# A change to a kernel

A Trainium2 kernel in raw Bass. Each change is traced through the code before it is run; then its result is given, and at the end why.

## The inputs

From the reference program:

~~~python
kernel_name = 'mk_adj_resnorm_d1_adj_r2_ecdd06'
_drawn_inputs = setup_inputs
def setup_inputs(seed: int=0):
    np.random.seed(seed)
    _w = jnp.asarray
    def _rec_inputs():
        import jax
        import jax.numpy as jnp
        _gk = jax.random.key(seed)
        x = 7.22e-05 + 1 * jax.random.normal(jax.random.fold_in(_gk, 1), (4096, 512), jnp.float32)
        _w = (1.0 + jnp.arange(4096, dtype=jnp.float32)) ** (-0.5)
        _w = _w / _w.mean()
        _pij = jnp.clip(0.000488281 * _w[:, None] * _w[None, :], 0.0, 1.0)
        _a = jax.random.uniform(jax.random.fold_in(_gk, 2), (4096, 4096)) < _pij
        _af = _a.astype(jnp.float32)
        adj = _af
        return (x, adj)
    x, adj = _rec_inputs()
    def _L0_gnn_setup():
        import jax, jax.numpy as jnp
        import numpy as np
        N = 4096
        D = 512
        key = jax.random.key(seed)
        ks = jax.random.split(key, 13)
        w_scale = 1.0 / np.sqrt(D)
        inp = {'query': jax.random.normal(ks[0], (N, D), dtype=jnp.float32), 'key': jax.random.normal(ks[1], (N, D), dtype=jnp.float32), 'value': jax.random.normal(ks[2], (N, D), dtype=jnp.float32), 'adj_matrix': jax.random.randint(ks[3], (N, N), 0, 2).astype(jnp.float32), 'Wq': jax.random.normal(ks[4], (D, D), dtype=jnp.float32) * w_scale, 'bq': jax.random.normal(ks[5], (D,), dtype=jnp.float32) * 0.01, 'Wk': jax.random.normal(ks[6], (D, D), dtype=jnp.float32) * w_scale, 'bk': jax.random.normal(ks[7], (D,), dtype=jnp.float32) * 0.01, 'Wv': jax.random.normal(ks[8], (D, D), dtype=jnp.float32) * w_scale, 'bv': jax.random.normal(ks[9], (D,), dtype=jnp.float32) * 0.01, 'Wm': jax.random.normal(ks[10], (D, D), dtype=jnp.float32) * w_scale, 'bm': jax.random.normal(ks[11], (D,), dtype=jnp.float32) * 0.01}
        return inp
    _L0_gnn_all = _L0_gnn_setup()
    _L0_gnn_in = {k: v for k, v in _L0_gnn_all.items() if k in ('key', 'value', 'Wq', 'bq', 'Wk', 'bk', 'Wv', 'bv', 'Wm', 'bm')}
    del _L0_gnn_all
    return {'x': x, 'adj': adj, 'L0_gnn_key': _L0_gnn_in['key'], 'L0_gnn_value': _L0_gnn_in['value'], 'L0_gnn_Wq': _L0_gnn_in['Wq'], 'L0_gnn_bq': _L0_gnn_in['bq'], 'L0_gnn_Wk': _L0_gnn_in['Wk'], 'L0_gnn_bk': _L0_gnn_in['bk'], 'L0_gnn_Wv': _L0_gnn_in['Wv'], 'L0_gnn_bv': _L0_gnn_in['bv'], 'L0_gnn_Wm': _L0_gnn_in['Wm'], 'L0_gnn_bm': _L0_gnn_in['bm']}
def setup_inputs(seed=0):
    import zlib
    import numpy as np
    out = dict(_drawn_inputs(seed))
    spreads = {}
    factors = {'L0_gnn_bq': 61.364, 'L0_gnn_bk': 64.0, 'L0_gnn_bv': 6.99, 'L0_gnn_bm': 6.509}
    for name, (base, spread) in spreads.items():
        noise = np.random.default_rng([zlib.crc32(name.encode()), seed]).standard_normal(out[name].shape)
        drawn = base * np.exp(spread * noise) if base else spread * noise
        out[name] = jnp.asarray(drawn.astype(out[name].dtype))
    for name, factor in factors.items():
        out[name] = (out[name] * factor).astype(out[name].dtype)
    return out
~~~

## The kernel

This version passes the check below. Parts that the changes do not touch are left out, as marked.

~~~python
from contextlib import ExitStack, contextmanager
import concourse.bass as bass
from concourse import mybir
F32 = mybir.dt.float32
BF16 = mybir.dt.bfloat16
I32 = mybir.dt.int32
ALU = mybir.AluOpType
ACT = mybir.ActivationFunctionType
AX_X = mybir.AxisListType.X
P = 128
N = 4096
D = 512
DC = D // P
T = 36
R = 114
# ... lines 16 to 20 left out
CH = 2
# ... lines 22 to 25 left out
NB = N // 512
QBL = T // 4
BT = 9
LB = T // BT
CELLS = BT * G8
LIST = 48
PASSES = LIST // 8
# ... lines 33 to 44 stand in the diff
TINY = 1e-5
C_ID = 0
# ... lines 47 to 49 left out
C_SUMS = C_SEL + BT
# ... lines 51 to 59 left out
def build(nc, adj_tiles, adj_cols, key, valueT, x, xT, wq, wk, wv, wmT, bm, consts, table, out):
    with ExitStack() as ctx:
        def sb(name, shape, dt=F32):
            return ctx.enter_context(nc.sbuf_tensor(name, shape, dt))
        def sem(name):
            return ctx.enter_context(nc.semaphore(name))
        bank = [ctx.enter_context(nc.psum_tensor(f"bank{i}", [P, 512], F32)) for i in range(8)]
        cst = sb("cst", [P, C_ALL])
        ident = cst[:, C_ID:C_ID + P]
# ... lines 69 to 72 left out
        tile_select = cst[0:CELLS, C_SEL:C_SEL + BT]
        ident16 = sb("ident16", [P, P], BF16)
        ones = sb("ones", [P, P])
        M = sb("M", [P, DC, D])
        w_row = sb("w_row", [P, D])
# ... lines 78 to 84 stand in the diff
        cell_need = sb("cell_need", [CELLS, LB])
        lead = sb("lead", [CELLS, 2])
        bit = sb("bit", [CELLS, SHIFTS])
        no_bit = sb("no_bit", [CELLS, SHIFTS])
        first_slot = sb("first_slot", [CELLS, 1], I32)
        digit = sb("digit", [CELLS, SHIFTS], I32)
# ... lines 91 to 106 left out
        any_ = sb("any", [P, K4, T, G8], BF16)
        O = big[:, :].rearrange("p (t d) -> p t d", t=T)
# ... lines 109 to 120 stand in the diff
        size = sb("size", [P, SLOTS])
        probT = sb("probT", [P, CH * R])
        keyT_flat = keyT[:, :, :].rearrange("p a k -> p (a k)")
        at_beta, at_rest = (keyT_flat[:, i * 512:(i + 1) * 512].rearrange("p (e k) -> p e k", e=DC) for i in range(2))
        bm_row = score[0:1, 0:D]
        adj_flat = adj_g[:, :, :, :].rearrange("p b c k -> p (b c k)")
# ... lines 127 to 129 left out
        v_out = [qT[:, 1, :, :], y_buf[:, DC:2 * DC, :], qT[:, 0, :, :]]
        G = y_buf[:, 0:DC, :]
# ... lines 132 to 149 left out
        index_now = sb("index_now", [P, 2 * CH], I32)
# ... lines 151 to 157 left out
        weights_in = sem("weights_in")
        weights2_in = [sem(f"weights2_in{i}") for i in range(DC)]
# ... lines 160 to 175 stand in the diff
        spare_sb = sem("spare_sb")
        wide_bias_sb = sem("wide_bias_sb")
# ... lines 178 to 181 left out
        wide_sum_sb = sem("wide_sum_sb")
        v_ps = sem("v_ps")
        v_sb = sem("v_sb")
        v_stored = [sem(f"v_stored{i}") for i in range(VS)]
# ... lines 186 to 196 left out
        bits_sb = sem("bits_sb")
        shifted = sem("shifted")
# ... lines 199 to 205 stand in the diff
        q_ps = sem("q_ps")
        q_sb = sem("q_sb")
        c_sb = sem("c_sb")
        keyT_ps = sem("keyT_ps")
        keyT_sb = sem("keyT_sb")
        adjT_ps = sem("adjT_ps")
# ... lines 212 to 223 left out
        pv_ps = sem("pv_ps")
# ... lines 225 to 240 left out
        g_xT_in = sem("g_xT_in")
        g_q_ps = sem("g_q_ps")
# ... lines 243 to 249 stand in the diff
        g_adjT_sb = sem("g_adjT_sb")
        g_score_ps = sem("g_score_ps")
# ... lines 252 to 273 left out
        out_tiles = out.rearrange("(t r) d -> t r d", r=P)
        table_blocks = table.rearrange("(b k r) d -> b r k d", k=4, r=P)
# ... lines 276 to 283 stand in the diff
        QUNITS = QBL * DC
        AHEAD = DC + 1
        LAST_QUERY = QUNITS - 1 - AHEAD
        V_SLOT = (0, 1, 2, 0, 1, 2, 0, 1)
        V_USES = [V_SLOT.count(i) for i in range(VS)]
        def one_tile(ap, t):
            return ap[bass.ds(t, 1)].rearrange("a p d -> p (a d)")
        def wait_apart(eng, s, value):
            eng.wait_ge(s, value)
            eng.sem_inc(passed, 1)
        def trees_of(i):
            return TREES[i] if i < len(TREES) else []
        def list_step(i):
            for b, at in LIST_AT.items():
                if at <= i <= at + PASSES + 1:
                    return b, i - at
            return None, None
        def sqrt_of(i):
# ... lines 302 to 314 stand in the diff
                eng.wait_ge(rounds_ready, 1)
                n = eng.value_load(rounds_i[0:1, 0:1], min_val=0, max_val=MAXR)
# ... lines 317 to 321 left out
        def _(sp):
            def load_xT(nb):
                sp.wait_ge(q_ps, DC * (nb - 1))
                sp.dma_start(col_buf[nb % 2][:, :, 0:QR], xT[nb]).then_inc(cols_in[nb % 2], 16)
            def load_x(t):
                if t >= XB:
                    sp.wait_ge(y_sb, t - XB + 1)
                sp.dma_start(x_buf[:, t % XB, :], x_tiles[t]).then_inc(x_in[t % XB], 16)
            def store(t):
                sp.wait_ge(fin_sb, t + 1)
                sp.dma_start(out_tiles[t], y_buf[:, t % YB, :]).then_inc(stored[t % YB], 16)
            for e in range(DC):
                sp.dma_start(v_left[:, e, :], wv[e * P:(e + 1) * P, :]).then_inc(weights2_in[e], 16)
            sp.dma_start(cst[:, :], consts).then_inc(cst_in, 16)
            sp.dma_start(bm_row, bm).then_inc(bm_in, 16)
            sp.dma_start(w_left, wq.rearrange("(e p) d -> p e d", p=P)).then_inc(weights_in, 16)
# ... lines 338 to 346 stand in the diff
                if i % 4 == 0 and i // 4 + 2 < QBL:
                    load_xT(i // 4 + 2)
                if i >= 1 and i + XB - 1 < T:
                    load_x(i + XB - 1)
            sp.wait_ge(last_sb, 1)
            sp.dma_start(out_tiles[T - 1][:, HD:D], y_buf[:, (T - 1) % YB, HD:D]).then_inc(stored[(T - 1) % YB], 16)
            sp.wait_ge(rounds_ready, 1)
            rounds = sp.value_load(rounds_i[0:1, 0:1], min_val=0, max_val=MAXR)
            for i in range(YB):
                sp.wait_ge(stored[i], 16 * (len(range(i, T, YB)) + (i == (T - 1) % YB)))
            sp.sem_inc(again, 1)
            with overflow(sp, rounds) as n:
                with sp.Fori(0, n) as r:
                    with sp.Fori(0, QBL) as nb:
                        wait_apart(sp, g_q_sb, (r * QBL + nb) * DC + 1)
                        sp.dma_start(g_xT, xT[bass.ds(nb, 1)].rearrange("a p d n -> p (a d) n")).then_inc(g_xT_in, 16)
                sp.wait_ge(g_p_all, 2)
                with sp.Fori(0, T) as t:
                    sp.dma_start(y_buf[:, 0, :], one_tile(x_tiles, t)).then_inc(g_x_in, 16)
                    wait_apart(sp, g_fin, t + 1)
                    sp.dma_start(one_tile(out_tiles, t), y_buf[:, 1, :]).then_inc(g_stored, 16)
# ... lines 368 to 415 stand in the diff
            for t, units in ((2, 1), (3, 2), (4, 4), (5, 6), (6, 8), (7, 10), (8, 12)):
                pool.wait_ge(v_ps, units)
                load_adj(t)
            pool.wait_ge(prep_ps, DC + 2)
            load_adj(9)
# ... lines 421 to 451 stand in the diff
                    with pool.Fori(0, QBL) as nb:
                        block_no = r * QBL + nb
                        for j in range(4):
                            it = block_no * 4 + j
                            if j == 0:
                                wait_apart(pool, g_index, r * (2 * CH * LB) + 2 * CH * LB)
                            wait_apart(pool, g_pv_ps, it + 1)
# ... lines 459 to 461 left out
                            wait_apart(pool, g_copied, it + 1)
                            for c in range(CH):
                                pool.indirect_dma_start(
                                    adj_g[:, 0, c, :], None, adj_cols,
                                    bass.IndirectOffsetOnAxis(index_now[:, CH + c:CH + c + 1], 0),
# ... lines 467 to 476 stand in the diff
            def value_rows(t):
                nb, k = t // DC, t % DC
                if t == 0:
                    pe.wait_ge(prep_sb, DC)
                if k == 0:
                    pe.wait_ge(cols_in[nb % 2], 16 * (nb // 2 + 1))
# ... lines 483 to 487 left out
                mm.then_inc(v_ps, 1)
            def project(u, ps, first=0, last=DC - 1):
                nb, a = u // DC, u % DC
                if a == 0 and first == 0:
                    pe.wait_ge(cols_in[nb % 2], 16 * ((NB + nb) // 2 + 1))
# ... lines 493 to 497 left out
            def lists(b):
                pe.wait_ge(any_sb, (b + 1) * BT)
                if b > 2:
                    pe.wait_ge(index_ready, b * (2 * CH))
                for k in range(K4):
                    mm = nc.tensor.matmul(list_bank(b)[0:CELLS, k * P:(k + 1) * P],
                                          any_[:, k, b * BT:(b + 1) * BT, :].rearrange("p t g -> p (t g)"),
                                          ident16[:, :], start=True, stop=True)
                mm.then_inc(list_ps, 1)
# ... lines 507 to 510 left out
            def spread_slots(b):
                pe.wait_ge(shifted, (b + 1) * (2 * SHIFTS))
                for c in range(CH):
                    mm = nc.tensor.matmul(slot_bank(b)[:, c * BT:(c + 1) * BT], dense[0][:, c * P:(c + 1) * P],
                                          tile_select, start=True, stop=True)
                mm.then_inc(spread_ps, 1)
# ... lines 517 to 544 left out
            for t in range(3 * DC, UNITS):
                value_rows(t)
                if t == 14:
                    pe.wait_ge(prep_sb, 2 * DC + 1)
                    lists(0)
                if t == 16:
                    sum_counts(0)
# ... lines 552 to 591 stand in the diff
                pe.wait_ge(q_sb, (t // 4 + 1) * DC)
                if t >= 1:
# ... lines 594 to 598 left out
            def prob_transposes(t):
# ... lines 600 to 603 left out
                for c in range(CH):
                    mm = nc.tensor.transpose(bank[4][:, c * R:(c + 1) * R], score[0:R, c * P:(c + 1) * P], ident[0:R, 0:R])
# ... lines 606 to 625 stand in the diff
            adj_transposes(0)
            for i in range(T + 1):
# ... lines 628 to 630 left out
                if step == 0:
                    lists(b)
                if step == 1:
# ... lines 634 to 641 stand in the diff
                        mm = nc.tensor.matmul(bank[6][0:1, k * P:k * P + CELLS], lead[:, k:k + 1], ident[0:CELLS, 0:CELLS],
                                              start=True, stop=True)
# ... lines 644 to 659 left out
            with overflow(pe) as n:
                pe.sem_inc(g_pv_ps, 1)
                with pe.Fori(0, n) as r:
# ... lines 663 to 668 left out
                    with pe.Fori(0, QBL) as nb:
# ... lines 670 to 675 left out
                                                      start=(d == 0), stop=(d == DC - 1))
                            mm.then_inc(g_q_ps, 1)
# ... lines 678 to 688 stand in the diff
                                mm = nc.tensor.transpose(bank[2][0:R, c * P:(c + 1) * P], adj_g[:, 0, c, 0:R], ident)
                            mm.then_inc(g_adjT_ps, 1)
                            wait_apart(pe, g_keyT_sb, it * CH + CH)
# ... lines 692 to 695 left out
                            wait_apart(pe, g_weight, it + 1)
                            for c in range(CH):
                                mm = nc.tensor.transpose(bank[4][:, c * R:(c + 1) * R], score[0:R, c * P:(c + 1) * P],
                                                         ident[0:R, 0:R])
# ... lines 700 to 712 stand in the diff
            def load_cols(j):
                if j < NB:
                    act.dma_start(col_buf[j % 2], valueT[j]).then_inc(cols_in[j % 2], 16)
                else:
                    act.dma_start(col_buf[j % 2][:, :, 0:QR], xT[j - NB]).then_inc(cols_in[j % 2], 16)
            def copy_value(t):
                nb, k = t // DC, t % DC
                act.wait_ge(v_ps, t + 1)
                slot = V_SLOT[nb]
                uses = V_SLOT[:nb].count(slot)
                if k == 0 and uses:
                    act.wait_ge(v_stored[slot], 16 * uses)
                nc.scalar.activation(v_out[slot][:, k, :], bank[4 + t % 2][:, :], ACT.Copy).then_inc(v_sb, 1)
                if k == DC - 1:
# ... lines 727 to 733 stand in the diff
                    act.wait_ge(vsum_part, nb * DC + d)
                nc.scalar.activation(v_spare, col_buf[nb % 2][:, d, :], ACT.Copy,
                                     accum_out=v_part[:, nb, d:d + 1]).then_inc(vsum_part, 1)
# ... lines 737 to 740 left out
            for a in range(DC):
                act.wait_ge(prep_ps, a + 1)
                nc.scalar.activation(G[:, a, :], bank[a][:, :], ACT.Copy).then_inc(prep_sb, 1)
            for t in range(UNITS):
                add_values(t // DC, t % DC)
                copy_value(t)
                if t == 3 * DC - 1:
# ... lines 748 to 751 left out
                    nc.scalar.activation(small[:, 8:8 + DC], bank[7][:, 0:DC], ACT.Identity, scale=INV_SCALE,
# ... lines 753 to 762 stand in the diff
                if u == 0:
                    act.wait_ge(u_sb, DC)
                if u in (0, DC):
                    act.wait_ge(v_stored[2 if u == 0 else 0], 16 * V_USES[2 if u == 0 else 0])
                if nb >= QB:
                    act.wait_ge(score_ps, (nb - QB + 1) * 4)
                nc.scalar.activation(qT[:, nb % QB, a, 0:QR], ps[:, 0:QR], ACT.Identity, bias=u_col[:, a:a + 1]
# ... lines 770 to 775 stand in the diff
                for c in range(CH):
                    act.wait_ge(keyT_ps, t * CH + c + 1)
                    nc.scalar.activation(keyT[:, :, c * P:(c + 1) * P],
                                         key_bank[c][:, :].rearrange("p (a k) -> p a k", a=DC), ACT.Copy
                                         ).then_inc(keyT_sb, 1)
            def copy_adj(t):
                act.wait_ge(adjT_ps, t + 1)
                if t >= 1:
                    act.wait_ge(prod_sb, t)
                nc.scalar.activation(adjT[0:R, :], bank[2][0:R, 0:SLOTS], ACT.Copy).then_inc(adjT_sb, 1)
            def sizes(t):
                act.wait_ge(prod_sb, t + 1)
                nc.scalar.activation(size[0:R, :], score[0:R, 0:SLOTS], ACT.Abs).then_inc(abs_sb, 1)
# ... lines 789 to 795 left out
            def copy_prob(t):
                act.wait_ge(probT_ps, t + 1)
                if t >= 1:
                    act.wait_ge(pv_ps, t)
                nc.scalar.activation(probT[:, :], bank[4][:, 0:CH * R], ACT.Copy).then_inc(probT_sb, 1)
# ... lines 801 to 804 left out
            def finish_half(t):
                y = y_buf[0:R, t % YB, 0:HD]
                act.wait_ge(shift_sb, sum(1 for k in range(T + 1) if sqrt_of(k)))
# ... lines 808 to 810 left out
                act.dma_start(out_tiles[t][:, 0:HD], y_buf[:, t % YB, 0:HD]).then_inc(stored[t % YB], 16)
            def finish(t, i):
                act.wait_ge(shift_sb, sum(1 for k in range(i if i < T - 1 else i + 1) if sqrt_of(k)))
# ... lines 814 to 838 left out
            with overflow(act) as n:
                act.sem_inc(g_q_sb, 1)
                with act.Fori(0, n) as r:
                    with act.Fori(0, QBL) as nb:
# ... lines 843 to 847 left out
                        for j in range(4):
                            it = block_no * 4 + j
# ... lines 850 to 872 left out
        def _(dve):
# ... lines 874 to 905 left out
            def number(b):
                dve.wait_ge(list_ps, b + 1)
                nc.vector.scalar_tensor_tensor(left[:, b, :], list_bank(b)[0:CELLS, :], 0.0, descending, ALU.is_gt, ALU.mult
                                               ).then_inc(left_sb, 1)
            def count(b):
                dve.wait_ge(left_sb, b + 1)
                if b >= 1:
                    dve.wait_ge(spread_ps, b)
                    dve.wait_ge(took, b * (2 * PASSES))
                nc.vector.tensor_scalar(lw, left[:, b, :], 0.0, 0.0, ALU.is_gt, ALU.add,
                                        accum_out=cell_count[:, b:b + 1]).then_inc(counted, 1)
                for k in range(2):
                    nc.vector.memset(dense[k], 0.0).then_inc(cleared, 1)
                dve.wait_ge(counted, b + 1)
                dve.wait_ge(cleared, 2 * (b + 1))
            def take_8(b, i):
                k = b * (2 * PASSES) + 2 * i
                src = left[:, b, :] if i == 0 else lw
                if i:
                    dve.wait_ge(took, k)
                row = dense[0][:, 8 * i:8 * i + 8]
                nc.vector.max(row, src).then_inc(took, 1)
                dve.wait_ge(took, k + 1)
                nc.vector.match_replace(lw, row, src, 0.0).then_inc(took, 1)
            def shift_bits(b):
                dve.wait_ge(sums_ps, b + 1)
                first = list_bank(b)[0:CELLS, 64:65]
                if b >= 1:
                    dve.wait_ge(shifted, b * (2 * SHIFTS))
                nc.vector.tensor_scalar(first_slot[:, :], first, float(SLOTS - 1), None, ALU.min).then_inc(first_sb, 1)
                nc.vector.tensor_tensor(cell_need[:, b:b + 1], first, cell_count[:, b:b + 1], ALU.add).then_inc(need_sb, 1)
                dve.wait_ge(first_sb, b + 1)
                nc.vector.tensor_tensor(digit[:, :], first_slot[:, 0:1].broadcast_to([CELLS, SHIFTS]),
                                        cst[0:CELLS, C_BIT:C_BIT + SHIFTS].bitcast(I32), ALU.bitwise_and).then_inc(digit_sb, 1)
                dve.wait_ge(digit_sb, b + 1)
                nc.vector.tensor_scalar(bit[:, :], digit[:, :], 0.0, None, ALU.is_gt).then_inc(bits_sb, 1)
                nc.vector.tensor_scalar(no_bit[:, :], digit[:, :], 0.0, None, ALU.is_le).then_inc(bits_sb, 1)
                dve.wait_ge(bits_sb, 2 * (b + 1))
            def shift_lists(b):
                dve.wait_ge(took, (b + 1) * (2 * PASSES))
                wide = LIST
                for k in range(SHIFTS):
                    by = 1 << k
                    low, high = dense[k % 2], dense[(k + 1) % 2]
                    moved = min(wide, ROOM - by)
                    if k:
                        dve.wait_ge(shifted, b * (2 * SHIFTS) + 2 * k)
                    nc.vector.tensor_scalar(high[:, 0:wide], low[:, 0:wide], no_bit[:, k:k + 1], None, ALU.mult
                                            ).then_inc(shifted, 1)
                    dve.wait_ge(shifted, b * (2 * SHIFTS) + 2 * k + 1)
                    nc.vector.scalar_tensor_tensor(high[:, by:by + moved], low[:, 0:moved], bit[:, k:k + 1],
                                                   high[:, by:by + moved], ALU.mult, ALU.add).then_inc(shifted, 1)
                    wide = min(wide + by, ROOM)
            def index_slots(b):
                dve.wait_ge(spread_ps, b + 1)
                tiles = slice(b * BT, (b + 1) * BT)
                for c in range(CH):
                    v = slot_bank(b)[:, c * BT:(c + 1) * BT]
                    nc.vector.tensor_scalar(index[:, tiles, c], v, -1.0, float(N), ALU.mult, ALU.add
                                            ).then_inc(index_ready, 1)
# ... lines 966 to 974 stand in the diff
                nc.vector.tensor_reduce(lead[:, 0:1], cell_count[:, :], AX_X, ALU.max).then_inc(lead_sb, 1)
                nc.vector.tensor_reduce(lead[:, 1:2], cell_need[:, :], AX_X, ALU.max).then_inc(lead_sb, 1)
            def count_rounds():
# ... lines 978 to 985 left out
                nc.vector.tensor_scalar(small[0:1, 47:48], small[0:1, 45:46], float(ROOM - LIST), small[0:1, 46:47],
                                        ALU.add, ALU.max).then_inc(lead_sb, 1)
                dve.wait_ge(lead_sb, 6)
                nc.vector.tensor_scalar(small[0:1, 61:62], small[0:1, 47:48], float(ROOM), small[0:1, 60:61],
                                        ALU.is_gt, ALU.mult).then_inc(lead_sb, 1)
                dve.wait_ge(lead_sb, 7)
                nc.vector.tensor_copy(rounds_i[:, :], small[0:1, 61:62]).then_inc(rounds_ready, 1)
            def key_bias(t):
# ... lines 994 to 996 left out
                nc.vector.tensor_tensor_reduce(c_prod[0:R, :], x_buf[0:R, t % XB, :], w_row[0:R, :], 1.0, kappa[0:R, 0:1],
                                               ALU.mult, ALU.add, accum_out=c_cols[0:R, t:t + 1]).then_inc(c_sb, 1)
            def bias_columns():
                dve.wait_ge(prep_ps, 2 * DC + 3)
                for a in range(DC):
                    if a:
                        dve.wait_ge(u_sb, a)
                    nc.vector.tensor_tensor_reduce(c_prod[:, 0:P], bank[1][:, a * P:(a + 1) * P], ident, INV_SCALE, 0.0,
                                                   ALU.mult, ALU.add, accum_out=u_col[:, a:a + 1]).then_inc(u_sb, 1)
            def value_sums():
                dve.wait_ge(vsum_part, UNITS)
                nc.vector.tensor_reduce(v_col[:, :], v_part[:, :, :].rearrange("p b d -> p d b"), AX_X, ALU.add
                                        ).then_inc(v_col_sb, 1)
                dve.wait_ge(v_col_sb, 1)
                for d in range(DC):
# ... lines 1012 to 1019 stand in the diff
                            nc.vector.tensor_scalar(wide[:, e, :], ones[:, :], cst[:, C_B + n * DC + e:C_B + n * DC + e + 1],
                                                    None, ALU.mult).then_inc(wide_bias_sb, 1)
                if t == 10:
                    bias_columns()
                    number(0)
                    count(0)
                    for k in range(PASSES):
                        take_8(0, k)
                    shift_bits(0)
# ... lines 1029 to 1040 stand in the diff
                p = t % 2
                dve.wait_ge(score_ps, t + 1)
# ... lines 1043 to 1047 left out
                nc.vector.scalar_tensor_tensor(s, bank[3][0:R, 0:SLOTS], c_cols[0:R, t:t + 1], adjT[0:R, :],
                                               ALU.add, ALU.mult).then_inc(prod_sb, 1)
                dve.wait_ge(abs_sb, t + 1)
                nc.vector.tensor_scalar(size[0:R, :], size[0:R, :], TINY, MASKED, ALU.is_lt, ALU.mult).then_inc(tiny_sb, 1)
# ... lines 1052 to 1067 left out
            def add_x(t):
                y = y_buf[0:R, t % YB, :]
                dve.wait_ge(pv_ps, t + 1)
                if t == DC:
                    dve.wait_ge(v_stored[1], 16 * V_USES[1])
# ... lines 1073 to 1075 left out
                if t < T - 1:
                    nc.vector.scalar_tensor_tensor(y, bank[5][0:R, :], r_denom[0:R, t:t + 1], x_buf[0:R, t % XB, :],
                                                   ALU.mult, ALU.add).then_inc(y_sb, 1)
# ... lines 1079 to 1086 left out
            def last_statistics(t):
                y = y_buf[0:R, t % YB, :]
                for h in range(2):
                    part = slice(h * HD, (h + 1) * HD)
                    dve.wait_ge(pv_ps, t + 1 + h)
                    nc.vector.scalar_tensor_tensor(y[:, part], half_bank[h], r_denom[0:R, t:t + 1],
                                                   x_buf[0:R, t % XB, part], ALU.mult, ALU.add).then_inc(y_sb, 1)
# ... lines 1094 to 1106 left out
            for i in range(T + 1):
# ... lines 1108 to 1119 left out
                    statistics(i - 1)
                if i == T:
# ... lines 1122 to 1129 stand in the diff
                    count(b)
                if step is not None and step < PASSES:
                    take_8(b, step)
                if step == PASSES:
                    shift_bits(b)
                    shift_lists(b)
# ... lines 1136 to 1139 left out
                if i == T:
                    y = y_buf[0:R, (T - 1) % YB, HD:D]
                    dve.wait_ge(shift_sb, sum(1 for k in range(T + 1) if sqrt_of(k)))
# ... lines 1143 to 1148 left out
            with overflow(dve) as n:
# ... lines 1150 to 1156 left out
                with dve.Fori(0, n) as r:
                    for b in range(LB):
# ... lines 1159 to 1165 left out
                        for c in range(CH):
                            nc.vector.tensor_tensor(g_spread[:, c, :].rearrange("p (g s) -> p g s", g=G8), group_mask,
                                                    slots[:, c * SPC:(c + 1) * SPC].unsqueeze(1)
                                                    .broadcast_to([CELLS, G8, SPC]), ALU.mult).then_inc(g_spread_sb, 1)
# ... lines 1170 to 1177 left out
                    with dve.Fori(0, QBL) as nb:
                        block_no = r * QBL + nb
                        for j in range(4):
                            it = block_no * 4 + j
# ... lines 1182 to 1292 left out
def kernel(x, adj, L0_gnn_key, L0_gnn_value, L0_gnn_Wq, L0_gnn_bq, L0_gnn_Wk, L0_gnn_bk, L0_gnn_Wv, L0_gnn_bv,
# ... lines 1294 to 1300 left out
    arrays = layout(rows, *given)
    nc = bacc.Bacc("TRN2", target_bir_lowering=False, num_devices=1)
# ... lines 1303 to 1309 stand in the diff
    result = np.empty((N, D), np.float32)
    for t in range(T):
        result[rows[t]] = tiles[t, :len(rows[t])]
    return result
~~~

## The check

Each version is built for the chip and then run in the instruction-level simulator with its race detector on. The run must end, and the outputs must be finite and agree with the reference within bounds. A version can fail by a data race, a semaphore race, a deadlock, NaN or inf, wrong values, a read of memory that it has not written, or a refusal by the build. The simulator fills memory that was never written with NaN and refuses most reads of bytes that still belong to an earlier tile.

## Change 1, to the kernel above

~~~diff
--- before.py
+++ after.py
@@ -33,12 +33,13 @@
 ROUND_PASSES = GS // 8
 SHIFTS = 8
 ROOM = SLOTS - 2
-KV = 4
+KD = 4
+VD = 4
+AD = 4
 XB = 4
 YB = 8
 VS = 3
 QB = 2
-EARLY = 4
 AB = 4
 INV_SCALE = 1.0 / float(N) ** 0.5
 MASKED = -1e9
@@ -78,7 +79,6 @@
         left = sb("left", [CELLS, LB, GK])
         slots = sb("slots", [CELLS, GS])
         index = sb("index", [P, T, 2 * CH], I32)
-        half_index = sb("half_index", [P, EARLY, CH], I32)
         c_cols = sb("c_cols", [P, T])
         small = sb("small", [P, 64])
         cell_count = sb("cell_count", [CELLS, LB])
@@ -109,12 +109,11 @@
         qT = sb("qT", [P, QB, DC, 512])
         v_left = qT[:, 0, :, :]
         m_right = qT[:, 1, :, :]
-        kv = sb("kv", [P, KV, CH, 2 * D])
-        kv_flat = kv[:, :, :, :].rearrange("p b c d -> p (b c d)")
-        kv_half = KV // 2 * CH * 2 * D
-        w_left, w_right = (kv_flat[:, kv_half + i * 2048:kv_half + (i + 1) * 2048].rearrange("p (e d) -> p e d", e=DC)
-                           for i in range(2))
-        adj_g = sb("adj_g", [P, KV, CH, P])
+        key_g = sb("key_g", [P, KD, CH, D])
+        key_flat = key_g[:, :, :, :].rearrange("p b c d -> p (b c d)")
+        w_left, w_right = (key_flat[:, i * 2048:(i + 1) * 2048].rearrange("p (e d) -> p e d", e=DC) for i in range(2))
+        v_g = sb("v_g", [P, VD, CH, D])
+        adj_g = sb("adj_g", [P, AD, CH, P])
         keyT = sb("keyT", [P, DC, SLOTS])
         adjT = sb("adjT", [P, SLOTS])
         score = sb("score", [P, D])
@@ -160,16 +159,15 @@
         bm_in = sem("bm_in")
         adj_in = [sem(f"adj_in{i}") for i in range(AB)]
         cols_in = [sem(f"cols_in{i}") for i in range(2)]
-        table_in = sem("table_in")
         x_in = [sem(f"x_in{i}") for i in range(XB)]
-        adj_gathered = [sem(f"adj_gathered{i}") for i in range(KV)]
-        gathered = [sem(f"gathered{i}") for i in range(KV)]
-        v_gathered = [sem(f"v_gathered{i}") for i in range(EARLY)]
+        adj_gathered = [sem(f"adj_gathered{i}") for i in range(AD)]
+        key_gathered = [sem(f"key_gathered{i}") for i in range(KD)]
+        v_gathered = [sem(f"v_gathered{i}") for i in range(VD)]
         stored = [sem(f"stored{i}") for i in range(YB)]
         filled = sem("filled")
         prep_ps = sem("prep_ps")
         prep_sb = sem("prep_sb")
-        kv_zeroed = sem("kv_zeroed")
+        gather_zeroed = sem("gather_zeroed")
         bias_dot = sem("bias_dot")
         wide_sb = sem("wide_sb")
         spare_ps = sem("spare_ps")
@@ -199,7 +197,6 @@
         took = sem("took")
         spread_ps = sem("spread_ps")
         index_ready = sem("index_ready")
-        half_ready = sem("half_ready")
         lead_sb = sem("lead_sb")
         lead_ps = sem("lead_ps")
         rounds_ready = sem("rounds_ready")
@@ -243,7 +240,8 @@
         g_q_sb = sem("g_q_sb")
         g_copied = sem("g_copied")
         g_adj_in = sem("g_adj_in")
-        g_kv_in = sem("g_kv_in")
+        g_key_in = sem("g_key_in")
+        g_v_in = sem("g_v_in")
         g_keyT_ps = sem("g_keyT_ps")
         g_keyT_sb = sem("g_keyT_sb")
         g_adjT_ps = sem("g_adjT_ps")
@@ -276,8 +274,8 @@
         HD = D // 2
         half_bank = (bank[5][0:R, 0:HD], bank[7][0:R, 0:HD])
         key_bank = (bank[0], bank[1])
-        FIRST = 18
-        TREES = [[18], [19], [20], [21], [22, 23], [24], [25], [26], [27], [28], [29], [30], [31], [32], [33], [34], [35]]
+        FIRST = 20
+        TREES = [[t] for t in range(FIRST, T)]
         LIST_AT = {2: 8, 3: 17}
         COUNTS = 25
         UNITS = NB * DC
@@ -302,13 +300,19 @@
             last = {T - 1: [T - 4, T - 3, T - 2], T: [T - 1]}
             return last[i] if i in last else list(range(i - 5, i - 1)) if i % 4 == 1 and 5 <= i < T - 1 else []
         def finish_of(i):
-            return sqrt_of(i) if i >= T - 1 else sqrt_of(i - 1)
+            if i == T:
+                return sqrt_of(i)
+            if i >= T - 2:
+                ready = sqrt_of(T - 3)
+                return ready[:3] if i == T - 2 else ready[3:] + sqrt_of(i)
+            ahead = [sqrt_of(i - k) for k in range(1, 4)]
+            return ahead[0][0:2] if ahead[0] else ahead[1][2:3] if ahead[1] else ahead[2][3:4]
         def q_unit(i):
             return AHEAD + i if AHEAD + i < QUNITS else None
         def list_bank(b):
             return bank[7] if b < 2 else bank[6]
         def slot_bank(b):
-            return bank[2] if b < 1 else bank[6]
+            return bank[2] if b < 2 else bank[6]
         @contextmanager
         def overflow(eng, n=None):
             if n is None:
@@ -338,9 +342,6 @@
             sp.dma_start(w_right, wk.rearrange("(e p) d -> p e d", p=P)).then_inc(weights_in, 16)
             for t in range(XB):
                 load_x(t)
-            sp.wait_ge(v_ps, UNITS - DC)
-            for nb in range(NB):
-                sp.dma_start(table[nb * 512:(nb + 1) * 512, 0:D], key[nb * 512:(nb + 1) * 512, :]).then_inc(table_in, 16)
             for i in range(T + 1):
                 for t in finish_of(i - 1):
                     store(t)
@@ -368,48 +369,42 @@
                     wait_apart(sp, g_stored, t * 16 + 16)
         @block.gpsimd
         def _(pool):
-            def gather(t):
-                b = t % KV
-                if t % BT == 0:
-                    pool.wait_ge(index_ready, (t // BT + 1) * (2 * CH))
-                if t >= KV:
-                    pool.wait_ge(pv_ps, t - KV + 1)
-                for c in range(CH):
-                    pool.indirect_dma_start(
-                        kv[:, b, c, :], None, table,
-                        bass.IndirectOffsetOnAxis(index[:, t, c:c + 1], 0),
-                        bounds_check=N - 1, oob_is_err=False,
-                    ).then_inc(gathered[b], 16)
-                if t >= KV:
-                    gather_adj(t)
             def load_adj(t):
                 if t >= AB:
                     pool.wait_ge(adj_used, t - AB + 1)
                 pool.dma_start(adj_buf[t % AB][:, 0:AW], adj_tiles[t]).then_inc(adj_in[t % AB], 16)
             def gather_keys(t):
+                b = t % KD
+                if t % BT == 0:
+                    pool.wait_ge(index_ready, (t // BT + 1) * (2 * CH))
+                if t >= KD:
+                    pool.wait_ge(keyT_ps, (t - KD + 1) * CH)
                 for c in range(CH):
                     pool.indirect_dma_start(
-                        kv[:, t, c, 0:D], None, key,
+                        key_g[:, b, c, :], None, key,
                         bass.IndirectOffsetOnAxis(index[:, t, c:c + 1], 0),
                         bounds_check=N - 1, oob_is_err=False,
-                    ).then_inc(gathered[t], 16)
+                    ).then_inc(key_gathered[b], 16)
             def gather_values(t):
+                b = t % VD
+                if t >= VD:
+                    pool.wait_ge(pv_ps, t - VD + 1)
                 for c in range(CH):
                     pool.indirect_dma_start(
-                        kv[:, t, c, D:2 * D], None, table.rearrange("n (h d) -> (n h) d", h=2),
-                        bass.IndirectOffsetOnAxis(half_index[:, t, c:c + 1], 0),
-                        bounds_check=2 * N - 1, oob_is_err=False,
-                    ).then_inc(v_gathered[t], 16)
+                        v_g[:, b, c, :], None, table,
+                        bass.IndirectOffsetOnAxis(index[:, t, c:c + 1], 0),
+                        bounds_check=N - 1, oob_is_err=False,
+                    ).then_inc(v_gathered[b], 16)
             def gather_adj(t):
-                b = t % KV
-                if t >= KV:
-                    pool.wait_ge(adjT_ps, t - KV + 1)
+                b = t % AD
+                if t >= AD:
+                    pool.wait_ge(adjT_ps, t - AD + 1)
                 for c in range(CH):
                     pool.indirect_dma_start(
                         adj_g[:, b, c, :], None, adj_cols,
                         bass.IndirectOffsetOnAxis(index[:, t, CH + c:CH + c + 1], 0),
                     ).then_inc(adj_gathered[b], 16)
-            nc.gpsimd.memset(kv_flat[:, 0:kv_half], 0.0).then_inc(kv_zeroed, 1)
+            nc.gpsimd.memset(v_g[:, :, :, :], 0.0).then_inc(gather_zeroed, 1)
             pool.wait_ge(prep_ps, 1)
             for t in range(2):
                 load_adj(t)
@@ -421,31 +416,33 @@
             pool.wait_ge(prep_ps, 2 * DC + 2)
             load_adj(10)
             pool.wait_ge(prep_ps, 2 * DC + 3)
-            nc.gpsimd.memset(kv_flat[:, kv_half:2 * kv_half], 0.0).then_inc(kv_zeroed, 1)
+            nc.gpsimd.memset(key_flat, 0.0).then_inc(gather_zeroed, 1)
             for t, units in ((11, 13), (12, 15), (13, 17), (14, 19), (15, 21)):
                 pool.wait_ge(v_ps, units)
                 load_adj(t)
-            pool.wait_ge(kv_zeroed, 2)
+            pool.wait_ge(gather_zeroed, 2)
             pool.wait_ge(index_ready, 2 * CH)
-            for t in range(EARLY):
-                gather_keys(t)
-                gather_adj(t)
-                if t + 16 < FIRST:
-                    load_adj(t + 16)
+            for t, units in ((16, 23), (17, 25), (18, 27), (19, 29)):
+                gather_keys(t - 16)
+                gather_adj(t - 16)
+                pool.wait_ge(v_ps, units)
+                load_adj(t)
             for i in range(3):
                 for t in trees_of(i):
                     load_adj(t)
-            pool.wait_ge(spare_sb, KV)
+            pool.wait_ge(spare_sb, VD)
             for i in range(VS):
                 pool.wait_ge(v_stored[i], 16 * V_USES[i])
-            pool.wait_ge(half_ready, CH)
-            for t in range(EARLY):
+            for t in range(VD):
                 gather_values(t)
-            pool.wait_ge(table_in, 16 * NB)
-            for i in range(1, T - KV + 1):
-                for t in trees_of(i + 2):
+            for i in range(T):
+                if i >= 1 and i + VD - 1 < T:
+                    gather_values(i + VD - 1)
+                for t in trees_of(i + 3):
                     load_adj(t)
-                gather(i + KV - 1)
+                if i + KD < T:
+                    gather_keys(i + KD)
+                    gather_adj(i + KD)
             with overflow(pool) as n:
                 pool.wait_ge(g_zeroed, 1)
                 with pool.Fori(0, n) as r:
@@ -467,10 +464,15 @@
                                 ).then_inc(g_adj_in, 16)
                             for c in range(CH):
                                 pool.indirect_dma_start(
-                                    kv[:, 0, c, :], None, table,
+                                    key_g[:, 0, c, :], None, key,
                                     bass.IndirectOffsetOnAxis(index_now[:, c:c + 1], 0),
                                     bounds_check=N - 1, oob_is_err=False,
-                                ).then_inc(g_kv_in, 16)
+                                ).then_inc(g_key_in, 16)
+                                pool.indirect_dma_start(
+                                    v_g[:, 0, c, :], None, table,
+                                    bass.IndirectOffsetOnAxis(index_now[:, c:c + 1], 0),
+                                    bounds_check=N - 1, oob_is_err=False,
+                                ).then_inc(g_v_in, 16)
         @block.tensor
         def _(pe):
             bias = [cst[:, C_B + i * DC:C_B + (i + 1) * DC] for i in range(3)]
@@ -552,40 +554,43 @@
                 if t == 20:
                     pe.wait_ge(prep_sb, 2 * DC)
                     spread_slots(0)
-            pe.wait_ge(wide_sum_sb, DC)
-            for d in range(DC):
-                mm = nc.tensor.matmul(bank[6][:, :], at_rest[:, d, :], G[:, d, :], start=False, stop=(d == DC - 1))
-            mm.then_inc(spare_ps, 1)
+                if t == 30:
+                    lists(1)
             pe.wait_ge(v_sb, UNITS)
             pe.wait_ge(u_sb, DC)
             for u in range(AHEAD):
                 if u == 1:
-                    lists(1)
-                if u == 2:
                     sum_counts(1)
+                if u == 3:
+                    pe.wait_ge(wide_sum_sb, DC)
+                    for d in range(DC):
+                        mm = nc.tensor.matmul(bank[6][:, :], at_rest[:, d, :], G[:, d, :], start=False, stop=(d == DC - 1))
+                    mm.then_inc(spare_ps, 1)
+                if u == 4:
+                    pe.wait_ge(index_ready, 2 * CH)
+                    spread_slots(1)
                 if u >= 2:
                     pe.wait_ge(q_sb, u - 1)
                 project(u, bank[4 + u % 2])
             pe.wait_ge(q_sb, AHEAD)
-            pe.wait_ge(spare_sb, KV)
+            pe.wait_ge(spare_sb, VD)
             def keys(t):
-                pe.wait_ge(gathered[t % KV], (t // KV + 1) * (16 * CH))
+                pe.wait_ge(key_gathered[t % KD], (t // KD + 1) * (16 * CH))
                 if t >= 1:
                     pe.wait_ge(keyT_sb, t * CH)
                 for c in range(CH):
                     for a in range(DC):
-                        mm = nc.tensor.transpose(key_bank[c][:, a * P:(a + 1) * P], kv[:, t % KV, c, a * P:(a + 1) * P],
+                        mm = nc.tensor.transpose(key_bank[c][:, a * P:(a + 1) * P], key_g[:, t % KD, c, a * P:(a + 1) * P],
                                                  ident)
                     mm.then_inc(keyT_ps, 1)
             def adj_transposes(t):
-                pe.wait_ge(adj_gathered[t % KV], (t // KV + 1) * (16 * CH))
+                pe.wait_ge(adj_gathered[t % AD], (t // AD + 1) * (16 * CH))
                 if t >= 1:
                     pe.wait_ge(adjT_sb, t)
                 if t == 0:
-                    pe.wait_ge(index_ready, 2 * CH)
-                    pe.wait_ge(half_ready, CH)
+                    pe.wait_ge(index_ready, 2 * (2 * CH))
                 for c in range(CH):
-                    mm = nc.tensor.transpose(bank[2][0:R, c * P:(c + 1) * P], adj_g[:, t % KV, c, 0:R], ident)
+                    mm = nc.tensor.transpose(bank[2][0:R, c * P:(c + 1) * P], adj_g[:, t % AD, c, 0:R], ident)
                 mm.then_inc(adjT_ps, 1)
             def scores(t):
                 pe.wait_ge(keyT_sb, (t + 1) * CH)
@@ -606,20 +611,19 @@
                 mm.then_inc(probT_ps, 1)
             def values(t):
                 pe.wait_ge(probT_sb, t + 1)
-                if t < EARLY:
-                    pe.wait_ge(v_gathered[t], 16 * CH)
+                pe.wait_ge(v_gathered[t % VD], (t // VD + 1) * (16 * CH))
                 if t >= 1:
                     pe.wait_ge(y_sb, t)
                 if t < T - 1:
                     for c in range(CH):
-                        mm = nc.tensor.matmul(bank[5][0:R, :], probT[:, c * R:(c + 1) * R], kv[:, t % KV, c, D:2 * D],
+                        mm = nc.tensor.matmul(bank[5][0:R, :], probT[:, c * R:(c + 1) * R], v_g[:, t % VD, c, :],
                                               start=(c == 0), stop=(c == CH - 1))
                     mm.then_inc(pv_ps, 1)
                     return
                 for h in range(2):
                     for c in range(CH):
                         mm = nc.tensor.matmul(half_bank[h], probT[:, c * R:(c + 1) * R],
-                                              kv[:, t % KV, c, D + h * HD:D + (h + 1) * HD],
+                                              v_g[:, t % VD, c, h * HD:(h + 1) * HD],
                                               start=(c == 0), stop=(c == CH - 1))
                     mm.then_inc(pv_ps, 1)
             keys(0)
@@ -634,8 +638,6 @@
                     sum_counts(b)
                 if step == PASSES + 1:
                     spread_slots(b)
-                if i == 1:
-                    spread_slots(1)
                 if i == COUNTS + 1:
                     pe.wait_ge(lead_sb, 2)
                     for k in range(2):
@@ -678,11 +680,11 @@
                         wait_apart(pe, g_q_sb, block_no * DC + (DC + 1))
                         for j in range(4):
                             it = block_no * 4 + j
-                            wait_apart(pe, g_kv_in, it * (16 * CH) + 16 * CH)
+                            wait_apart(pe, g_key_in, it * (16 * CH) + 16 * CH)
                             for c in range(CH):
                                 for a in range(DC):
                                     mm = nc.tensor.transpose(key_bank[c][:, a * P:(a + 1) * P],
-                                                             kv[:, 0, c, a * P:(a + 1) * P], ident)
+                                                             key_g[:, 0, c, a * P:(a + 1) * P], ident)
                                 mm.then_inc(g_keyT_ps, 1)
                             wait_apart(pe, g_adj_in, it * (16 * CH) + 16 * CH)
                             for c in range(CH):
@@ -700,13 +702,14 @@
                             mm.then_inc(g_probT_ps, 1)
                             wait_apart(pe, g_probT_sb, it + 1)
                             wait_apart(pe, g_o, it + 1)
+                            wait_apart(pe, g_v_in, it * (16 * CH) + 16 * CH)
                             for c in range(CH):
-                                mm = nc.tensor.matmul(bank[5][0:R, :], probT[:, c * R:(c + 1) * R], kv[:, 0, c, D:2 * D],
+                                mm = nc.tensor.matmul(bank[5][0:R, :], probT[:, c * R:(c + 1) * R], v_g[:, 0, c, :],
                                                       start=(c == 0), stop=(c == CH - 1))
                             mm.then_inc(g_pv_ps, 1)
                 for k in range(2):
                     pe.wait_ge(g_wide, k + 1)
-                    nc.tensor.matmul(bank[k][:, :], (score, keyT_flat)[k][:, 0:P], kv[:, 1, CH - 1, D:2 * D],
+                    nc.tensor.matmul(bank[k][:, :], (score, keyT_flat)[k][:, 0:P], v_g[:, 1, CH - 1, :],
                                      start=True, stop=True).then_inc(g_rows_ps, 1)
         @block.scalar
         def _(act):
@@ -727,7 +730,7 @@
                     act.wait_ge(vsum_part, t + 1)
                     load_cols(nb + 2)
                     act.wait_ge(v_sb, t + 1)
-                    act.dma_start(table_blocks[nb][:, :, D:2 * D], v_out[slot]).then_inc(v_stored[slot], 16)
+                    act.dma_start(table_blocks[nb], v_out[slot]).then_inc(v_stored[slot], 16)
             def add_values(nb, d):
                 act.wait_ge(cols_in[nb % 2], 16 * (nb // 2 + 1))
                 if nb + d:
@@ -753,10 +756,6 @@
                                          accum_out=kappa[:, :]).then_inc(prep_sb, 1)
                     act.wait_ge(prep_ps, 2 * DC + 2)
                     nc.scalar.activation(w_row[:, :], bank[0][:, :], ACT.Identity, scale=INV_SCALE).then_inc(prep_sb, 1)
-            act.wait_ge(spare_ps, 1)
-            act.wait_ge(kv_zeroed, 2)
-            for b in range(KV):
-                nc.scalar.activation(kv[96:P, b, CH - 1, D:2 * D], bank[6][96:P, :], ACT.Copy).then_inc(spare_sb, 1)
             def copy_q(u, ps):
                 nb, a = u // DC, u % DC
                 act.wait_ge(q_ps, u + 1)
@@ -770,6 +769,11 @@
                                      ).then_inc(q_sb, 1)
             for u in range(AHEAD):
                 copy_q(u, bank[4 + u % 2])
+                if u == 2:
+                    act.wait_ge(spare_ps, 1)
+                    act.wait_ge(gather_zeroed, 1)
+                    for b in range(VD):
+                        nc.scalar.activation(v_g[96:P, b, CH - 1, :], bank[6][96:P, :], ACT.Copy).then_inc(spare_sb, 1)
             def copy_keys(t):
                 if t >= 1:
                     act.wait_ge(score_ps, t)
@@ -966,9 +970,6 @@
                     nc.vector.scalar_tensor_tensor(index[:, tiles, CH + c], v, -float(T),
                                                    cst[:, C_BA + b * BT:C_BA + (b + 1) * BT],
                                                    ALU.mult, ALU.add).then_inc(index_ready, 1)
-                    if b == 0:
-                        nc.vector.tensor_scalar(half_index[:, :, c], v[:, 0:EARLY], -2.0, float(2 * N + 1),
-                                                ALU.mult, ALU.add).then_inc(half_ready, 1)
             def lead_cells():
                 dve.wait_ge(counted, LB)
                 dve.wait_ge(need_sb, LB)
@@ -1012,8 +1013,6 @@
                     nc.vector.tensor_copy(at_rest[:, d, P - 1:P], v_col[:, d:d + 1]).then_inc(wide_sum_sb, 1)
             for t in range(FIRST):
                 reduce_tile(t)
-                if t == FIRST - 2:
-                    value_sums()
                 if t == 2:
                     for wide, n in ((wide_q, 0), (wide_k, 1)):
                         for e in range(DC):
@@ -1029,12 +1028,15 @@
                     shift_lists(0)
                 if t == 13:
                     index_slots(0)
-            number(1)
-            count(1)
-            for k in range(PASSES):
-                take_8(1, k)
-            shift_bits(1)
-            shift_lists(1)
+                if t == 2 * BT - 1:
+                    number(1)
+                    count(1)
+                    for k in range(PASSES):
+                        take_8(1, k)
+                    shift_bits(1)
+                    shift_lists(1)
+            value_sums()
+            index_slots(1)
             dve.wait_ge(prep_sb, 2 * DC + 2)
             key_bias(0)
             def soften(t):
@@ -1122,8 +1124,6 @@
                     last_statistics(T - 1)
                 if step == PASSES + 1:
                     index_slots(b)
-                if i == 1:
-                    index_slots(1)
                 for t in trees_of(i):
                     reduce_tile(t)
                 if step == 0:
@@ -1303,7 +1303,7 @@
     args = {n: nc.dram_tensor(n, a.shape, mybir.dt.from_np(a.dtype), kind="ExternalInput").ap()
             for n, a in arrays.items()}
     out = nc.dram_tensor("out", (ROWS, D), F32, kind="ExternalOutput").ap()
-    table = nc.dram_tensor("table", (N, 2 * D), F32).ap()
+    table = nc.dram_tensor("table", (N, D), F32).ap()
     build(nc, table=table, out=out, **args)
     r = run_bass_kernel_spmd(nc, [arrays], core_ids=[0])
     tiles = r.results[0]["out"].reshape(T, P, D)
~~~

### Trace

1. Hunks in order.
 - Constants: `KV` and `EARLY` become `KD = VD = AD = 4`.
 - SBUF: `half_index` goes; `kv` splits into `key_g` and `v_g`; `w_left`/`w_right` fill `key_flat`.
 - Semaphores: `key_gathered`, `gather_zeroed`, `g_key_in` and `g_v_in` come in; `table_in`, `gathered`, `kv_zeroed`, `half_ready` and `g_kv_in` go.
 - Schedule: `FIRST` 20, one tile per tree, a new `finish_of`, and `slot_bank(1)` is bank 2.
 - SP: the copy of keys into the table goes.
 - Pool: separate key, value and adjacency gathers, main loop and overflow.
 - PE: `lists(1)` at t 30; sums, spare matmul and spread at u 1, 3, 4; new gather waits.
 - ACT: whole-row table store; spare copies after `copy_q(2)`.
 - DVE: list 1 at tile 17; `value_sums` and `index_slots(1)` after the tile loop.
 - Host: the table is (N, D).

2. Space and shapes. `kv` took 4·2·1024·4 = 32768 bytes; `key_g` and `v_g` take 16384 each. The sum is equal and `half_index` is gone. Each weight view is 2048 columns, so the two fill exactly 4·2·512 = 4096. `table_blocks[nb]` is now [128, 4, 512], the shape of `v_out[slot]`. A gather writes [128, 512] from rows of 512, for key and table alike.

3. Can the zeroing destroy weights? Of the two zeroed buffers, only `key_flat` holds weights, and its memset follows `pool.wait_ge(prep_ps, 2 * DC + 3)`, the wait that formerly guarded the half holding them. `v_g` has no weight alias and is zeroed at once. Key gathers follow `gather_zeroed >= 2`. ACT writes only `v_g`, so `gather_zeroed >= 1` covers it; both increments come from the Pool stream in order, the second after later waits.

4. Spare rows. ACT writes `v_g[96:P, b, CH - 1, :]` four times; value gathers wait `spare_sb` 4. Empty slots have v = 0, index 4096, above `bounds_check` 4095, so the row is skipped. The old half index served the same rule (2N+1). PE waits `spare_sb` before its first value matmul. The contents finish with the `at_rest` matmul at u 3, which continues bank 6 with `start=False`. Does another group enter bank 6 in between? `sum_counts(1)` belongs to list 1, whose bank is 7 (its body is left out); `lists(1)` writes 7, projections 4 and 5. None clears bank 6's bits. The next printed user of bank 6 is `lists(2)`, after `spare_sb`.

5. Gather reuse. First trip: keys 0..3 need `index_ready` 4 and no `keyT_ps` wait. Tile 4 at i=0 waits `keyT_ps` 2, that is keys(0) finished. Middle, tile 17 at i=13: `keyT_ps` 28, keys(13) finished. Last, tile 35 at i=31: 64, keys(31) finished. Values for tile 4 at i=1 wait `pv_ps` 1; tile 35 at i=32 waits 32. PE waits 32·(t//4+1) on each slot's semaphore, both column DMAs in full. The Trainium skill's DMA page warns against two in-flight DMAs on one semaphore; here no partial value is consumed, and a slot's next round starts only after PE passed the full count.
 Table rows are complete: every `v_stored[i]` is waited at 16·`V_USES[i]` before the first value gather.

6. Could the earlier key gather deadlock at a list boundary? Tile 18 is gathered at Pool i=14 and waits `index_ready` 12, set by `index_slots(2)` at DVE i=15 (8+7). By then Pool has issued keys up to 17 and values up to 17. PE at i=15 needs, for `spread_slots(2)`, only `shifted` from DVE i=14; its keys and values near 15..17 are loaded. Pool then resumes. List 3 likewise: tile 27 at Pool i=23 awaits DVE i=24, with keys and values to 26 issued. The exact PE loop calls are partly left out, but there is slack of a tile.

7. Adjacency loads. Trees are 20+i, ending with 35 at i=15. Pool preloads 20, 21, 22, waiting `adj_used` 17, 18, 19, all prelude tiles. At i=0, tile 23 waits 20. At i=12, tile 35 waits 32, met by tile 31 at DVE i=11. `lists(2)` at i=8 needs 27 tiles: tile 26 came at i=6. `lists(3)` at 17 needs 36: done at 15.

8. Prelude cycles. `lists(1)` comes after `value_rows(30)`, so `v_ps` reaches 31; Pool's thresholds 23, 25, 27, 29 lie below. Tile 17 can be reduced, `any_sb` reaches 18, and `number(1)` proceeds. `count(1)` wants `spread_ps` 1, given at t 20. `shift_bits(1)` wants `sums_ps` 2, given at u 1. DVE reduces 18 and 19, then `value_sums` wants `vsum_part` 32 from ACT, which does not depend on it. PE u 3 then passes. `index_slots(1)` wants `spread_ps` 2, given at u 4 after `shifted` 32. ACT at u 2 waits `spare_ps`, issued before `project(3)`; `project(3)` needs `q_sb` 2, `project(4)` needs 3, all already produced. No cycle.

9. Bank 2. `spread_slots(1)` would overwrite what `index_slots(0)` reads; `pe.wait_ge(index_ready, 2 * CH)` orders it. `adj_transposes(0)` waits `index_ready` 8, so DVE's reads for list 1 are over. Bank 7: before `lists(1)` PE passed `shifted` 16, which follows `shift_bits(0)`'s reads. The two collision candidates are ordered, including under the PSUM page's bank rule.

10. `finish_of`. `sqrt_of(5)` = 0..3: i=6 gives 0, 1; 7 gives 2; 8 gives 3; 9 gives none. i=30..32 give 24,25; 26; 27; i=33 none. i=34: 28,29,30; i=35: 31 and 32,33,34; i=36: 35. Each appears once and in order, as `fin_sb, t + 1` needs. `finish` at 34 counts eight batches, including 33; at 35 it includes batch 35. Slot reuse: tile 11 is added about i=12, tile 3 finished at 8 and stored at SP 9; tile 35 at 36 follows tile 27, stored at SP 33. Whether batch statistics sit in per-tile columns is in left-out lines and stays open.

11. Overflow. Both gathers to slot 0 follow `g_pv_ps, it + 1`. PE waits `g_key_in` before transposes and `g_v_in` before the value matmul, each 32 per trip. So `g_pv_ps` implies every reader of `index_now` finished. The closing matmuls read `v_g[:, 1, CH - 1, :]`, which keeps the spare rows.

12. Removed waits: `table_in` guarded key columns that no longer exist, and `half_ready` a removed tensor and, on PE, the reads of bank 2 by the removed instructions that wrote it. SP's `v_ps` wait guarded only that copy; `load_xT` keeps its `q_ps` wait, which implies that the previous user of that column buffer is consumed.

13. No fault is found in the printed lines. The riskiest new access is `spread_slots(1)` into bank 2, closed by the `index_ready` waits at u 4 and in `adj_transposes(0)`. Residual doubt lies in the delayed finishes and hidden aliases. The forecast is a pass.

Verdict before the run: it passes the check (chance of passing: 83 in 100).

### Result

The version passed the check. It also gave the right result on a Trainium2 chip.

## Why change 1 passed

A near version deadlocked:

~~~text
DeadlockException: Deadlock detected!
simulate(): machine quiescent with 5 timeline(s) still parked — deadlock:
  The program has branches, so an instruction said to be still to come may never run.
  Core 0: SP is stuck at I-207 (DMACopy, kernel.py:333): fin_sb (Sem200) is 34 and must be >= 35. Everything found on this core that adds to it has run; ACT I-4176 (Activation, kernel.py:809) is the last in program order.
  Core 0: ACT is stuck at I-4178 (DMACopy, kernel.py:812): fin_sb (Sem200) is 34 and must be >= 36. Everything found on this core that adds to it has run; ACT I-4176 (Activation, kernel.py:809) is the last in program order.
[cut]
~~~

From that version to this one:

~~~diff
--- before.py
+++ after.py
@@ -301,6 +301,9 @@
             return last[i] if i in last else list(range(i - 5, i - 1)) if i % 4 == 1 and 5 <= i < T - 1 else []
         def finish_of(i):
-            if i >= T - 1:
+            if i == T:
                 return sqrt_of(i)
+            if i >= T - 2:
+                ready = sqrt_of(T - 3)
+                return ready[:3] if i == T - 2 else ready[3:] + sqrt_of(i)
             ahead = [sqrt_of(i - k) for k in range(1, 4)]
             return ahead[0][0:2] if ahead[0] else ahead[1][2:3] if ahead[1] else ahead[2][3:4]
~~~

The place that could most easily break is the end of the new `finish_of`. Normal batches are spread over three later iterations, but the last two of those after i=33, i=35 and i=36, also return the closing batches. `sqrt_of(33)` is tiles 28 to 31.

In the near version `if i >= T - 1:` returned only `sqrt_of(i)`. So i=34 finished 28 and 29 through `ahead[0][0:2]`, and i=35 finished 32, 33 and 34. Tiles 30 and 31 were never finished, leaving 36 - 2 = 34 increments.

The message shows this: `fin_sb` is 34, and everything found that adds to it has run. SP needs 35, the wait `sp.wait_ge(fin_sb, t + 1)` for t=34, and ACT needs 36 for tile 35. No increment remains.

Here `return ready[:3] if i == T - 2 else ready[3:] + sqrt_of(i)` gives 28, 29, 30 at i=34 and 31, 32, 33, 34 at i=35. `if i == T:` then gives 35. All 36 tiles appear once and in order.

The deciding rule comes from the code, and the message confirms it: `fin_sb` counts finished tiles, so the lists must cover every tile before a store waits on its count.

The trace in hindsight. Step 10 decided it: it listed the finish batches up to "28,29,30; i=35: 31 and 32,33,34; i=36: 35", which recounts to 36 tiles. Step 13 ranked bank 2 as riskiest instead; the near version's failure was in the tail that step 10 had closed. Step 4 rested partly on the left-out body of `sum_counts`, step 6 on left-out PE loop calls, and step 10 left the statistics' columns open. The pass in the simulator and the right result on the chip settle these doubts for the inputs run. They do not show which left-out line closes each. Whether the overflow loop of step 11 ran any trip is not shown.

To carry over. When a change spreads a batch of work over later iterations while semaphore waits count finished tiles, list the tiles for the last iterations by hand and check that each appears exactly once before the store that waits on its count.
